# A change to a kernel

A Trainium2 kernel in raw Bass. Each change is traced through the code before it is run; then its result is given, and at the end why.

## The inputs

From the reference program:

~~~python
kernel_name = 'mk_vit_tower_cls_d1_tok_img768_r4_720362'
~~~

The reference program's inputs, by name, type and shape:

~~~text
x: float32 [16, 3, 96, 96]
cls_tok: float32 [1, 1, 192]
L0_tok_W_emb: float32 [768, 192]
L0_tok_b_emb: float32 [192]
L0_tok_pos_embedding: float32 [1, 37, 192]
L0_tok_cls_token: float32 [1, 1, 192]
L0_attn_qkv_w: float32 [576, 192]
L0_attn_out_w: float32 [192, 192]
L0_attn_anchor_q: float32 [1, 12, 192]
L0_attn_w_local: float32 []
L0_attn_w_stride: float32 []
L0_attn_w_global: float32 []
L0_ffn_Wg: float32 [192, 8]
L0_ffn_W1: float32 [8, 192, 768]
L0_ffn_b1: float32 [8, 768]
L0_ffn_W2: float32 [8, 768, 192]
L0_ffn_b2: float32 [8, 192]
~~~

## The kernel

This version passes the check below. Parts that the changes do not touch are left out, as marked.

~~~python
from contextlib import ExitStack
import numpy as np
import concourse.bass as bass
from concourse import mybir
F32 = mybir.dt.float32
F32R = mybir.dt.float32r
I32 = mybir.dt.int32
U32 = mybir.dt.uint32
ALU = mybir.AluOpType
ACT = mybir.ActivationFunctionType
AX = mybir.AxisListType
IMAGES = 16
# ... lines 13 to 19 left out
GROUPS = -(-IMAGES // PER)
# ... lines 21 to 31 left out
E, DF = 8, 768
# ... lines 33 to 35 left out
REGION = -(-TOK // SLOTS)
EXTRA = (TOP * TOK - 1) // SLOTS
TILES = E + EXTRA
EMPTY = E * REGION
PASS = DF // 2
AHEAD = 4
WARM = 30
HEAD = 128
TAIL = D - HEAD
WIDE = D + TAIL
ROW = WIDE + 2
DIRECT = GROUPS - 3
REPEATS = ((0, 1, 2), (3, 4, 5), (6, 7))
# ... lines 49 to 54 stand in the diff
def group(g):
    n = min(PER, IMAGES - PER * g)
    return g * GTOK, n * SEQ, n
CONSTS = {
    "ident": (128, 128),
    "band": (GTOK + 1, GTOK),
    "blk": (HALF, HALF),
    "ablk": (HA, HALF),
    "parity": (HALF, 2),
    "pair": (HALF, TW),
    "vmask": (GTOK, 2 * PER),
    "strided": (GTOK, GTOK),
    "tri": (GTOK, E * E),
# ... lines 68 to 115 left out
def build(nc, x, cls_tok, w_emb, b_emb, pos_emb, cls0, qkv_w, out_w, anchor_q, w_loc, w_str, w_glo,
# ... lines 117 to 120 left out
    with ExitStack() as ctx:
# ... lines 122 to 127 left out
        psum = ctx.enter_context(nc.psum_tensor("ps", [128, 8, 512], F32))
        ps = [psum[:, i, :] for i in range(8)]
# ... lines 130 to 137 left out
        ones = sb("ones", [128, 256])
# ... lines 139 to 177 left out
        qktok = sb("qktok", [GTOK + 1, KS, 2 * D])
# ... lines 179 to 241 left out
        before = const("before")
# ... lines 243 to 252 left out
        w1_in = sem("w1_in")
# ... lines 254 to 291 left out
        dv = sem("dv")
# ... lines 293 to 301 left out
        dv_embedded = sem("dv_embedded")
        dv_moments = sem("dv_moments")
        dv_features = sem("dv_features")
# ... lines 305 to 308 left out
        dv_windows = sem("dv_windows")
        dv_h2 = sem("dv_h2")
        dv_top = sem("dv_top")
        dv_logits = sem("dv_logits")
        dv_places = sem("dv_places")
# ... lines 314 to 337 left out
        ac_exp = sem("ac_exp")
        ac_v = sem("ac_v")
        ac_keys_turned = sem("ac_keys_turned")
        ac_local_queries = sem("ac_local_queries")
        ac_strided_queries = sem("ac_strided_queries")
        ac_global_queries = sem("ac_global_queries")
        ac_from_anchors = sem("ac_from_anchors")
# ... lines 345 to 379 left out
        def halves_of(bank, n):
            return bank.rearrange("p (i t) -> p i t", i=2)[:, :, 0:n]
# ... lines 382 to 389 left out
        def attention_over(engine):
            engine.wait_ge(pe_heads, GROUPS)
        @block.sync
        def _(sp):
# ... lines 394 to 413 left out
            for e in range(0, E, 2):
                sp.dma_start(w1s[:, e:e + 2, 0], w1[e:e + 2, 0:HEAD].rearrange("e p f -> p e f")).then_inc(w1_in, 16)
                sp.dma_start(w1s[0:TAIL, e:e + 2, 1], w1[e:e + 2, HEAD:D].rearrange("e p f -> p e f")).then_inc(w1_in, 16)
# ... lines 417 to 431 left out
            attention_over(sp)
# ... lines 433 to 454 left out
            for g in range(GROUPS):
                t0, n, _ = group(g)
                sp.wait_ge(dv_first, g + 1)
                sp.dma_start(sums[t0:t0 + n, :], first[0:n, g, :]).then_inc(sums_in, 16)
            for e in REPEATS[2]:
                repeat_high(e)
            sp.wait_ge(dv_tab, 1)
            for j in range(NS, TILES):
                sp.wait_ge(pe_tile_turned, j - NS + 1)
                sp.wait_ge(added, 16 * (j - NS + 1))
                load_tile(j)
            sp.wait_ge(added, 16 * TILES)
            flat = out.rearrange("b s d -> (b s) d")
            sp.dma_start(flat.rearrange("(q r) c -> q (r c)", q=IMAGES),
                         sums[0:TOK].rearrange("(q r) c -> q (r c)", q=IMAGES)).then_inc(out_done, 16)
            sp.wait_ge(out_done, 16)
        @block.tensor
        def _(pe):
# ... lines 473 to 478 stand in the diff
            def turn_patches(k):
                for wh in range(2):
                    u = 2 * k + wh
                    if wh:
                        pe.wait_ge(ac_patch_rows, k // 2 + 1)
                    else:
                        pe.wait_ge(dv_patch_rows, k // 2 + 1)
                    if u >= 4:
                        pe.wait_ge(ac_patches if wh else dv_patches, k - 1)
                    for w in range(3):
                        last = pe.transpose(ps[u % 4][:, w * ROWS:(w + 1) * ROWS],
                                            xr[:, 3 * wh + w, 8 * k:8 * k + 8, :].rearrange("p y x -> p (y x)"),
                                            ident[0:ROWS, 0:ROWS])
                    last.then_inc(pe_patch_turned, 1)
            def embed_part(g, k):
                t0, n, _ = group(g)
                ins = pe.matmul(ps[6 + g % 2][0:n, 0:D], xT[:, k, t0:t0 + n], wemb[:, k, :],
# ... lines 496 to 506 left out
            for k in range(KCH):
                turn_patches(k)
                if k == 1:
                    hold_clock(ps[4], 10)
                if k >= 2:
                    first_parts(k - 2)
                if k == 3:
                    hold_clock(ps[4], 4)
# ... lines 515 to 531 left out
            def turn_anchors():
# ... lines 533 to 541 left out
                for i in range(2):
                    anchors = aqT[:, i].rearrange("p h d -> p (h d)")
                    pe.transpose(ps[5][0:HALF, i * HA:(i + 1) * HA], anchors, ident[0:HA, 0:HA])
                    last = pe.matmul(ps[5][0:GTOK, 160 + i * HALF:160 + (i + 1) * HALF], ones[0:HA, 0:GTOK], anchors,
                                     start=True, stop=True)
                last.then_inc(pe_weights_turned, 1)
            def embed(g):
                pe.wait_ge(dv_embedded, g - 1)
                for k in range(KCH):
                    embed_part(g, k)
            def xhat_turn(g):
                t0, n, _ = group(g)
                pe.wait_ge(ac_xhat, g + 1)
                if g >= 4:
                    pe.wait_ge(dv_embedded, GROUPS)
# ... lines 557 to 564 left out
            hold_clock(ps[1], 2)
            xhat_turn(0)
            hold_clock(ps[1], 2)
            def project_qkv(g):
                t0, n, _ = group(g)
# ... lines 570 to 575 left out
                elif g == 1:
                    pe.wait_ge(dv_features, 1)
                if g >= 1:
                    pe.wait_ge(ac_keys_turned, g)
                for i in range(2):
                    k = HALF + 1 - i
                    last = pe.matmul(ps[2][0:n, 0:2 * D], xhT[0:k, i, t0:t0 + n], wT[0:k, i, 0:2 * D],
                                     start=(i == 0), stop=(i == 1))
                last.then_inc(pe_qk, 1)
                for i in range(2):
                    last = pe.matmul(ps[3][0:n, 0:D], xhT[0:HALF, i, t0:t0 + n], wT[0:HALF, i, 2 * D:3 * D],
                                     start=(i == 0), stop=(i == 1))
                last.then_inc(pe_v, 1)
# ... lines 589 to 595 stand in the diff
            def outputs(g, i):
                t0, n, imgs = group(g)
                w = n
                pe.wait_ge(dv_keys_values, g + 1)
                pe.wait_ge(dv_windows, 2 * g + 2)
                pe.wait_ge(gp_head_values, 2 * (g + 1))
                pe.wait_ge(ac_from_anchors, g + 1)
                if g >= 1:
                    pe.wait_ge(ac_heads, g)
                else:
                    pe.wait_ge(ac_xhat_turned, GROUPS)
                for a in range(2):
                    for r in range(PAIRS):
                        hh = i * HH + 2 * r + a
                        pe.matmul(ps[7][TW * r:TW * (r + 1), i * GTOK:i * GTOK + w], vexp[0:n, g % 2, hh, :],
                                  at[0:n, g % 2, hh, 0:w], start=(a == 0), stop=False, skip_group_check=True)
                for kind in range(2):
                    for b in range(imgs):
                        cols = slice(b * SEQ, (b + 1) * SEQ)
                        for r in range(PAIRS):
                            rows = slice(TW * r, TW * (r + 1))
                            last = pe.matmul(ps[7][rows, i * GTOK + b * SEQ:i * GTOK + (b + 1) * SEQ],
                                             kvb[rows, g % 2, i, kind * PER + b, :], qx[rows, g % 2, kind, i, cols],
                                             start=False, stop=(kind == 1 and b == imgs - 1), skip_group_check=True)
                if i == 1:
                    last.then_inc(pe_heads, 1)
            def key_sums(g):
                t0, n, _ = group(g)
                pe.wait_ge(dv_features, g + 1)
                if g >= 1:
                    pe.wait_ge(dv_key_sums, g)
                else:
# ... lines 628 to 633 stand in the diff
                t0, n, imgs = group(g)
                pe.wait_ge(ac_v, g + 1)
                for i in range(2):
                    keys = ktok[0:n, g % KS, i * HALF:(i + 1) * HALF]
                    c = i * (GTOK + PER)
                    pe.transpose(ps[3][0:HALF, c:c + n], keys, ident[0:n, 0:n])
                    last = pe.matmul(ps[3][0:HALF, c + n:c + n + imgs], keys, vmask[0:n, PER:PER + imgs], start=True, stop=True)
                last.then_inc(pe_keys_turned, 1)
            def turn_queries(g):
                t0, n, imgs = group(g)
                pe.wait_ge(dv_queries, g + 1)
                pe.wait_ge(dv_features, min(g + 2, GROUPS))
                for kind in range(2):
                    for i in range(2):
                        c = (2 * kind + i) * GTOK
                        last = pe.transpose(ps[2][0:HALF, c:c + n], qsc[0:n, g % 2, kind, i * HALF:(i + 1) * HALF],
                                            ident[0:n, 0:n])
# ... lines 651 to 658 stand in the diff
                last.then_inc(pe_queries_turned, 1)
            def through_anchors(g):
                t0, n, imgs = group(g)
                pe.wait_ge(ac_global_queries, g + 1)
                pe.wait_ge(ac_keys_turned, g + 1)
                if g == 0:
# ... lines 665 to 672 stand in the diff
                for i in range(2):
                    last = pe.matmul(ps[0][0:HA, 256 + i * PER:256 + i * PER + imgs], aq[:, i, :], kT[:, g % 3, i, n:n + imgs],
                                     start=True, stop=True)
                last.then_inc(pe_on_anchors, 1)
            def keys_values(g):
                n = group(g)[1]
                pe.wait_ge(gp_masked_values, 2 * (g + 1))
                if g >= 1:
                    pe.wait_ge(dv_windows, 2 * g)
                for i in range(2):
                    for r in range(PAIRS):
                        c = i * HALF + r * TW
                        last = pe.matmul(ps[5][TW * r:TW * (r + 1), i * KV:(i + 1) * KV], ktok[0:n, g % KS, c:c + TW],
                                         vm[0:n, g % 2, i, r].rearrange("p k c -> p (k c)"), start=True, stop=True)
                last.then_inc(pe_keys_values, 1)
            def scores(g, i):
                t0, n, _ = group(g)
                if i == 0:
                    pe.wait_ge(ac_keys_turned, g + 1)
# ... lines 692 to 699 stand in the diff
                    pe.wait_ge(dv_windows, 2 * g + 1)
                for r in range(PAIRS):
                    rows = slice(TW * r, TW * (r + 1))
                    last = pe.matmul(psum[0:n, 4 + r, 0:2 * n], kT[rows, g % 3, i, 0:n], qlb[rows, g % 2, i, :, 0:n],
                                     start=True, stop=True)
                last.then_inc(pe_scores, 1)
            def from_anchors(g):
                t0, n, _ = group(g)
                pe.wait_ge(dv_anchored, g + 1)
                for i in range(2):
                    last = pe.matmul(ps[0][0:HALF, i * GTOK:i * GTOK + n], aqT[:, i].rearrange("p h d -> p (h d)"),
                                     qas[:, g % 2, i, 0:n], start=True, stop=True)
                last.then_inc(pe_from_anchors, 1)
# ... lines 713 to 719 stand in the diff
                    last = pe.transpose(ps[1][0:HALF, i * GTOK:i * GTOK + n],
                                        row[0:n, g, 0, i * HALF:(i + 1) * HALF], ident[0:n, 0:n])
                last.then_inc(pe_x2_turned, 1)
            def logits(g):
                t0, n, _ = group(g)
                pe.wait_ge(ac_x2_turned, g + 1)
                for i in range(2):
                    last = pe.matmul(ps[1][0:n, 256:256 + E], x2T[:, g % 2, i, 0:n], wgs[:, i, :],
                                     start=(i == 0), stop=(i == 1))
                last.then_inc(pe_logits, 1)
# ... lines 730 to 736 stand in the diff
                pe.matmul(ps[4][0:n, 0:E], ones[0:GTOK, 0:n], run[:, g, :], start=False, stop=True).then_inc(pe_places, 1)
            def turn_combine(gs):
                pe.wait_ge(dv_combine, gs[-1] + 1)
                if gs[0] == 0:
                    pe.wait_ge(dv_windows, 2 * GROUPS)
                else:
                    pe.wait_ge(ac_combine_turned, 1)
                for g in gs:
                    n = group(g)[1]
                    last = pe.transpose(ps[5][0:E, (g - gs[0]) * GTOK:(g - gs[0]) * GTOK + n], comb[0:n, g, :], ident[0:n, 0:n])
                last.then_inc(pe_combine_turned, 1)
            def output_biases(gs):
                pe.wait_ge(ac_combine_turned, 1 if gs[0] == 0 else 2)
                if gs[0] == 0:
                    pe.wait_ge(dv_windows, 2 * GROUPS)
                    pe.wait_ge(ac_heads, GROUPS)
                else:
                    pe.wait_ge(dv_places, GROUPS)
                for g in gs:
# ... lines 756 to 836 stand in the diff
                    pe.wait_ge(dv_x_low, j - 1)
                pe.transpose(ps[j % 2][:, 0:SLOTS], xs[:, j % NS, 0:HEAD], ident)
                pe.transpose(ps[j % 2][:, SLOTS:2 * SLOTS],
                             xs[:, j % NS, HEAD:WIDE],
                             ident).then_inc(pe_tile_turned, 1)
            def of_expert(weights, expert):
                return weights[:, bass.ds(expert, 1)].rearrange("p e f -> p (e f)")
            def hidden(j, expert):
                pe.wait_ge(ac_x_high, j + 1)
                pe.wait_ge(dv_x_low, j + 1)
                for c in range(2):
                    if j >= 1:
# ... lines 849 to 912 left out
        def _(ve):
            links = [0]
            def link(ins):
                links[0] += 1
                ins.then_inc(dv, 1)
                ve.wait_ge(dv, links[0])
            ve.memset(ones[:], 1.0).then_inc(dv_one, 1)
# ... lines 920 to 958 left out
            def embedded(g):
                n = group(g)[1]
                ve.wait_ge(pe_embedded, g + 1)
                ve.tensor_tensor(h[0:n, g, :], ps[6 + g % 2][0:n, 0:D], hbase[0:n, :], ALU.add).then_inc(dv_embedded, 1)
                ve.wait_ge(dv_embedded, g + 1)
                moments(g, n, h[0:n, g, :])
            embedded(0)
            embedded(1)
            blend_from_largest()
            def features(g):
                t0, n, _ = group(g)
                src = ps[2][0:n, 0:2 * D]
                ve.wait_ge(pe_qk, g + 1)
                ve.wait_ge(ac_exp, g + 1)
# ... lines 973 to 986 stand in the diff
                link(ve.reciprocal(den[0:n], den[0:n]))
                if g >= 2:
                    ve.wait_ge(pe_queries_turned, 2 * (g - 1))
                ve.tensor_tensor(qsc[0:n, g % 2].rearrange("p a (h d) -> p a h d", d=HD),
                                 qtok[0:n, g % KS, :].rearrange("p (h d) -> p h d", d=HD).unsqueeze(1).broadcast_to([n, 3, HEADS, HD]),
                                 den[0:n].unsqueeze(3).broadcast_to([n, 3, HEADS, HD]), ALU.mult).then_inc(dv_queries, 1)
            def over_anchors(g):
                t0, n, imgs = group(g)
                r = reca[:, g % 2, :, 0:imgs]
                ve.wait_ge(pe_on_anchors, g + 1)
                link(ve.tensor_scalar(r, ps[0][0:HA, 256:256 + 2 * PER].rearrange("p (i b) -> p i b", i=2)[:, :, 0:imgs],
                                      EPS_DEN, None, ALU.max))
# ... lines 999 to 1012 left out
            def windows(g, i):
                t0, n, _ = group(g)
                ve.wait_ge(pe_scores, 2 * g + i + 1)
                ve.tensor_tensor(at[0:n, g % 2, HH * i:HH * (i + 1), 0:n].rearrange("p (r a) s -> p r a s", a=2),
                                 psum[0:n, 4:7, 0:2 * n].rearrange("p r (a s) -> p r a s", a=2),
                                 bandw[0:n, 0:n].unsqueeze(1).unsqueeze(1).broadcast_to([n, PAIRS, 2, n]),
                                 ALU.mult).then_inc(dv_windows, 1)
            def residual(g):
                t0, n, _ = group(g)
                ve.wait_ge(pe_projected, g + 1)
                ve.tensor_tensor(h[0:n, g, :], ps[0][0:n, 0:D], h[0:n, g, :], ALU.add).then_inc(dv_h2, 1)
                ve.wait_ge(dv_h2, g + 1)
                moments(g, n, h[0:n, g, :])
            def take_logits(g):
                n = group(g)[1]
                ve.wait_ge(pe_logits, g + 1)
                ve.tensor_copy(logit[0:n, g, :], ps[1][0:n, 256:256 + E]).then_inc(dv_logits, 1)
                ve.wait_ge(dv_logits, g + 1)
            def take_places(g):
                n = group(g)[1]
                ve.wait_ge(pe_places, g + 1)
                ve.tensor_copy(slot[0:n, g, :], ps[4][0:n, 0:E]).then_inc(dv_places, 1)
                ve.wait_ge(dv_places, g + 1)
            def route(g, found):
# ... lines 1037 to 1040 left out
                if g >= DIRECT:
                    search.then_inc(dv_logits, 1)
                    ve.wait_ge(dv_logits, g + 1)
# ... lines 1044 to 1051 left out
            def route_kept(g):
                route(g, logit[0:group(g)[1], g, :])
            def route_direct(g):
                ve.wait_ge(pe_logits, g + 1)
                route(g, ps[1][0:group(g)[1], 256:256 + E])
            def shares(g):
                n = group(g)[1]
                ve.wait_ge(ac_weight_exp, g + 1)
                link(ve.tensor_scalar(share[0:n, g, 1:2], share[0:n, g, 0:1], 1.0, None, ALU.add))
                link(ve.reciprocal(row[0:n, g, 0, WIDE:WIDE + 1], share[0:n, g, 1:2]))
                ve.wait_ge(gp_row, g + 1)
                link(ve.tensor_tensor(row[0:n, g, 1, WIDE:WIDE + 1], row[0:n, g, 0, WIDE:WIDE + 1], share[0:n, g, 0:1], ALU.mult))
            def send(g, placed):
                n = group(g)[1]
                choose = ve.tensor_tensor(pick[0:n], sel[0:n, g], placed.unsqueeze(1).broadcast_to([n, TOP, E]), ALU.mult)
                if g >= DIRECT:
                    choose.then_inc(dv_places, 1)
                    ve.wait_ge(dv_places, g + 1)
# ... lines 1070 to 1072 left out
                    ve.tensor_reduce(index[0:n, g, :], pick[0:n], AX.X, ALU.add).then_inc(dv_row, 1)
            def send_kept(g):
                send(g, slot[0:group(g)[1], g, :])
            def send_direct(g):
                ve.wait_ge(pe_places, g + 1)
                send(g, ps[4][0:group(g)[1], 0:E])
            def combine(g):
                n = group(g)[1]
                link(ve.tensor_scalar(part[0:n], sel[0:n, g, 0, :], row[0:n, g, 0, WIDE:WIDE + 1], None, ALU.mult))
                ve.scalar_tensor_tensor(comb[0:n, g, :], sel[0:n, g, 1, :], row[0:n, g, 1, WIDE:WIDE + 1], part[0:n],
                                        ALU.mult, ALU.add).then_inc(dv_combine, 1)
                ve.wait_ge(dv_combine, g + 1)
            ve.wait_ge(gp_route_zero, 3)
# ... lines 1086 to 1092 stand in the diff
                    blend_masks()
# ... lines 1094 to 1143 stand in the diff
            send_direct(GROUPS - 1)
            combine(GROUPS - 1)
            attention_over(ve)
            link(ve.tensor_scalar(xend[TAIL:BIAS_LO], ones[TAIL:BIAS_LO, 0:2].unsqueeze(2).broadcast_to([BIAS_LO - TAIL, 2, SLOTS]),
                                  0.0, None, ALU.mult))
            for r in (TAIL, BIAS_LO):
                link(ve.tensor_copy(xend[r:r + 1], ones[r:r + 1, 0:2].unsqueeze(2).broadcast_to([1, 2, SLOTS])))
            def weights_low(e):
                ve.wait_ge(ac_w1_high, e + 1)
                ve.tensor_tensor(w1lo[:, e, 0], w1s[:, e, 0], w1hi[:, e, 0].bitcast(F32), ALU.subtract)
                ve.tensor_tensor(w1lo[0:TAIL, e, 1], w1s[0:TAIL, e, 1], w1hi[0:TAIL, e, 1].bitcast(F32),
                                 ALU.subtract).then_inc(dv_w1_low, 1)
            ve.wait_ge(pe_counts, 1)
# ... lines 1157 to 1160 left out
            count, start, end, rest = (tiles[:, k, :] for k in range(4))
            link(ve.tensor_tensor(full[:], counts[:].unsqueeze(2).broadcast_to([1, E, REGION - 1]),
                                  const("full").rearrange("p (e r) -> p e r", e=E), ALU.is_gt))
            link(ve.tensor_reduce(count, full[:], AX.X, ALU.add))
            link(ve.tensor_tensor(ge[:, 0, 0:E, :], count.unsqueeze(1).broadcast_to([1, E, E]),
                                  tri[0:1].rearrange("p (a b) -> p a b", a=E), ALU.mult))
            link(ve.tensor_reduce(start, ge[:, 0, 0:E, :], AX.X, ALU.add))
            link(ve.tensor_tensor(end, start, count, ALU.add))
            link(ve.tensor_scalar(rest, count, -1.0, float(REGION), ALU.mult, ALU.add))
# ... lines 1170 to 1186 left out
            for g in range(GROUPS):
                t0, n, _ = group(g)
# ... lines 1189 to 1205 left out
        def _(ac):
# ... lines 1207 to 1226 left out
            def root(g, layer):
                t0, n, _ = group(g)
                u = GROUPS * layer + g + 1
                ac.wait_ge(dv_moments, u)
                ac.activation(rstd[0:n, g:g + 1], mv[0:n, g, 1:2], ACT.Ln, bias=epsv[0:n, 0:1]).then_inc(ac_log, 1)
                ac.activation(shift[0:n, g, 0:1], mv[0:n, g, 0:1], ACT.Copy, scale=-1.0).then_inc(ac_mean, 1)
                ac.wait_ge(ac_log, u)
                ac.activation(rstd[0:n, g:g + 1], rstd[0:n, g:g + 1], ACT.Exp, scale=-0.5).then_inc(ac_root, 1)
                ac.wait_ge(ac_root, u)
                ac.wait_ge(ac_mean, u)
                ac.activation(shift[0:n, g, 1:2], shift[0:n, g, 0:1], ACT.Copy, scale=rstd[0:n, g:g + 1]).then_inc(ac_shift, 1)
                ac.wait_ge(ac_shift, u)
                dst, done = (xn[0:n, g, :], ac_xhat) if layer == 0 else (row[0:n, g, 0, 0:D], ac_x2)
                ac.activation(dst, h[0:n, g, :], ACT.Identity, scale=rstd[0:n, g:g + 1], bias=shift[0:n, g, 1:2]).then_inc(done, 1)
            def xhat_out(g):
                t0, n, _ = group(g)
                ac.wait_ge(pe_xhat_turned, g + 1)
                ac.activation(xhT[0:HALF, :, t0:t0 + n],
# ... lines 1245 to 1252 left out
            root(0, 0)
# ... lines 1254 to 1256 left out
            root(1, 0)
# ... lines 1258 to 1265 left out
            def heads_out(g):
                t0, n, _ = group(g)
                ac.wait_ge(pe_heads, g + 1)
                if g >= 2:
                    ac.wait_ge(pe_projected, g - 1)
                ac.activation(oT[:, g % 2, :, 0:n],
                              ps[7][0:HALF, 0:2 * GTOK].rearrange("p (i t) -> p i t", i=2)[:, :, 0:n], ACT.Copy).then_inc(ac_heads, 1)
            def spread(g):
                t0, n, imgs = group(g)
# ... lines 1275 to 1287 left out
                ac.activation(qgT[:, g % 2, :, 0:n],
                              ps[1][0:HALF, 0:2 * GTOK].rearrange("p (i t) -> p i t", i=2)[:, :, 0:n], ACT.Copy).then_inc(ac_global_queries, 1)
            def weight(g):
                t0, n, _ = group(g)
                ac.wait_ge(dv_top, g + 1)
                ac.activation(share[0:n, g, 0:1], top[0:n, g, 0:1], ACT.Exp, bias=top[0:n, g, 1:2],
                              scale=-1.0).then_inc(ac_weight_exp, 1)
            def x2_out(g):
                t0, n, _ = group(g)
                ac.wait_ge(pe_x2_turned, g + 1)
                if g >= 2:
                    ac.wait_ge(pe_logits, g - 1)
                ac.activation(x2T[:, g % 2, :, 0:n],
                              ps[1][0:HALF, 0:2 * GTOK].rearrange("p (i t) -> p i t", i=2)[:, :, 0:n],
                              ACT.Copy).then_inc(ac_x2_turned, 1)
            patches_over(ac)
            def combine_out(c):
                lo, hi = 4 * c * GTOK, (4 * GTOK, TOK)[c]
                ac.wait_ge(pe_combine_turned, c + 1)
                ac.activation(cT[:, lo:hi], ps[5][0:E, 0:hi - lo], ACT.Copy).then_inc(ac_combine_turned, 1)
# ... lines 1308 to 1314 stand in the diff
                    if t - 1 >= 3:
                        ac.wait_ge(pe_scores, 2 * (t - 3))
                    ac.activation(kT[:, (t - 1) % 3, :, 0:n + imgs],
# ... lines 1318 to 1343 stand in the diff
                    ac.wait_ge(pe_from_anchors, g + 1)
# ... lines 1345 to 1352 stand in the diff
                    if t >= 1:
                        ac.wait_ge(dv_features, t)
                    ac.activation(qkexp[0:n, :], ps[2][0:n, 0:2 * D], ACT.Exp, bias=epsv[0:n, 1:2]).then_inc(ac_exp, 1)
                    ac.wait_ge(pe_v, t + 1)
# ... lines 1357 to 1362 stand in the diff
                    root(2, 0)
# ... lines 1364 to 1373 stand in the diff
                ac.wait_ge(pe_tile_turned, j + 1)
                if j >= 2:
                    ac.wait_ge(pe_hidden, 2 * (j - 1))
                ac.activation(xhi[:, j % 2], ps[j % 2][:, 0:2 * SLOTS].rearrange("p (i t) -> p i t", i=2), ACT.Copy)
                ac.activation(xend[0:TAIL, j % 2, :], ps[j % 2][0:TAIL, SLOTS:2 * SLOTS], ACT.Copy).then_inc(ac_x_high, 1)
            def weigh(j):
                ac.wait_ge(pe_answers, j + 1)
                if j >= 2:
                    ac.wait_ge(added, 16 * (j - 1))
                ac.activation(ys[:, j % 2, :], ps[6 + j % 2][:, 0:D], ACT.Copy,
                              scale=xs[:, j % NS, WIDE:WIDE + 1]).then_inc(ac_answers, 1)
            weights_high(5)
            combine_out(1)
            tokens_high(0)
            tokens_high(1)
            for j in range(TILES):
# ... lines 1390 to 1397 left out
                if j + 6 < E:
                    weights_high(j + 6)
# ... lines 1400 to 1405 left out
        def _(po):
# ... lines 1407 to 1446 left out
            for g in range(GROUPS):
                t0, n, imgs = group(g)
# ... lines 1449 to 1505 left out
~~~

## The check

Each version is built for the chip and then run in the instruction-level simulator with its race detector on. The run must end, and the outputs must be finite and agree with the reference within bounds. A version can fail by a data race, a semaphore race, a deadlock, NaN or inf, wrong values, a read of memory that it has not written, or a refusal by the build. The simulator fills memory that was never written with NaN and refuses most reads of bytes that still belong to an earlier tile.

## Change 1, to the kernel above

~~~diff
--- before.py
+++ after.py
@@ -49,6 +49,19 @@
 BIAS_LO = 96
 END = BIAS_LO + 1
 NS = 6
+FILL = (
+    (0, 0, 0, 0, 0, 0, 0),
+    (0, 0, 0, 0, 0, 0, 0),
+    (2, 0, 0, 0, 0, 0, 0),
+    (0, 3, 0, 1, 1, 0, 0),
+    (0, 1, 0, 1, 0, 0, 0),
+    (0, 1, 0, 1, 0, 0, 0),
+    (0, 1, 0, 1, 1, 1, 1),
+    (1, 2, 1, 1, 1, 1, 1),
+    (2, 2, 1, 1, 1, 1, 1),
+    (1, 0, 1, 2, 2, 1, 1),
+)
+TAIL_FILL = (3, 1, 5, 14)
 EPS_LN = 1e-5
 EPS_DEN = 1e-6
 ROWS = IMAGES * GRID
@@ -473,6 +486,9 @@
             def hold_clock(bank, count):
                 for _ in range(count):
                     pe.matmul(bank[:, 0:128], ones[:, 0:128], ones[:, 0:128], start=True, stop=True)
+            def hold_aside(count, bank=ps[7]):
+                for _ in range(count):
+                    pe.matmul(bank[96:128, 0:256], ones[:, 0:32], ones[:], start=True, stop=True)
             pe.wait_ge(dv_one, 1)
             hold_clock(ps[4], WARM)
             pe.wait_ge(ident_in, 16)
@@ -589,7 +605,7 @@
             def project_out(g):
                 t0, n, _ = group(g)
                 pe.wait_ge(ac_heads, g + 1)
-                pe.wait_ge(ac_from_anchors, min(g + 2, GROUPS))
+                pe.wait_ge(ac_from_anchors, g + 1)
                 for i in range(2):
                     last = pe.matmul(ps[0][0:n, 0:D], oT[:, g % 2, i, 0:n], woT[:, i, :], start=(i == 0), stop=(i == 1))
                 last.then_inc(pe_projected, 1)
@@ -628,6 +644,8 @@
                     pe.wait_ge(ac_weights, 6)
                 if g >= 3:
                     pe.wait_ge(dv_windows, 2 * (g - 2))
+                if g >= 5:
+                    pe.wait_ge(dv_places, g - 4)
                 pe.matmul(ps[4][0:n, 0:D], band[:, 0:n], ktok[:, g % KS, :], start=True, stop=True)
                 pe.matmul(ps[4][0:n, D:2 * D], strided[0:n, 0:n], ktok[0:n, g % KS, :], start=True, stop=True).then_inc(pe_key_sums, 1)
             def turn_keys(g):
@@ -651,8 +669,8 @@
                 last.then_inc(pe_queries_turned, 1)
                 if g == 0:
                     pe.wait_ge(ac_xhat_turned, 4)
-                if g >= 4:
-                    pe.wait_ge(dv_logits, g - 3)
+                if g >= 3:
+                    pe.wait_ge(dv_logits, g - 2)
                 for i in range(2):
                     last = pe.transpose(ps[1][0:HALF, i * GTOK:i * GTOK + n], qsc[0:n, g % 2, 2, i * HALF:(i + 1) * HALF],
                                         ident[0:n, 0:n])
@@ -665,8 +683,8 @@
                     pe.wait_ge(ac_xhat_turned, 3)
                 if g >= 1:
                     pe.wait_ge(ac_from_anchors, g)
-                if g >= 2:
-                    pe.wait_ge(dv_h2, g - 1)
+                if g >= 1:
+                    pe.wait_ge(dv_h2, g)
                 for i in range(2):
                     pe.matmul(ps[0][0:HA, i * GTOK:i * GTOK + n], aq[:, i, :], qgT[:, g % 2, i, 0:n],
                               start=True, stop=True)
@@ -692,8 +710,8 @@
                     pe.wait_ge(ac_local_queries, g + 1)
                     pe.wait_ge(dv_keys_values, g + 1)
                     pe.wait_ge(dv_key_sums, min(g + 3, GROUPS))
-                    if g >= 4:
-                        pe.wait_ge(dv_places, g - 3)
+                    if g >= 3:
+                        pe.wait_ge(dv_places, g - 2)
                     if g == 0:
                         pe.wait_ge(dv_embedded, GROUPS)
                 else:
@@ -713,7 +731,7 @@
             def x2_turn(g):
                 t0, n, _ = group(g)
                 pe.wait_ge(ac_x2, g + 1)
-                pe.wait_ge(ac_global_queries, min(g + 4, GROUPS))
+                pe.wait_ge(ac_global_queries, min(g + 3, GROUPS))
                 if g >= 1:
                     pe.wait_ge(dv_logits, g)
                 for i in range(2):
@@ -730,7 +748,7 @@
             def places(g):
                 t0, n, _ = group(g)
                 pe.wait_ge(dv_both, 2 * g + 1)
-                pe.wait_ge(dv_windows, 2 * min(g + 4, GROUPS))
+                pe.wait_ge(dv_windows, 2 * min(g + 3, GROUPS))
                 if g >= 1:
                     pe.wait_ge(dv_places, g)
                 pe.matmul(ps[4][0:n, 0:E], before[0:n, 0:n], both[0:n, g, :], start=True, stop=False)
@@ -756,81 +774,69 @@
                     t0, n, _ = group(g)
                     pe.matmul(ps[(6, 7, 4)[g // 2]][0:n, (g % 2) * 256:(g % 2) * 256 + D], cT[:, t0:t0 + n], b2s[:],
                               start=True, stop=True).then_inc(pe_out_bias, 1)
-            for t in range(GROUPS + 5):
-                if t == 3:
+            for t in range(GROUPS + 4):
+                if t == 2:
+                    pe.wait_ge(dv_embedded, 4)
+                if t == 4:
                     pe.wait_ge(wg_in, 32)
-                if 0 <= t - 3 < GROUPS:
-                    through_anchors(t - 3)
-                    keys_values(t - 3)
-                if t == 2:
-                    hold_clock(ps[5], 4)
                 if 0 <= t - 1 < GROUPS:
                     key_sums(t - 1)
                     turn_keys(t - 1)
+                hold_aside(FILL[t][0])
+                if 0 <= t - 3 < GROUPS:
+                    keys_values(t - 3)
                 if 1 <= t < 4:
                     xhat_turn(t + 1)
-                if t == GROUPS + 2:
-                    pe.wait_ge(ac_keys_turned, GROUPS)
-                    hold_clock(ps[3], 4)
-                if t == GROUPS + 3:
-                    hold_clock(ps[3], 3)
                 if 0 <= t - 4 < GROUPS:
-                    outputs(t - 4, 0)
-                if t == GROUPS + 3:
-                    hold_clock(ps[3], 1)
-                    x2_turn(GROUPS - 2)
-                    hold_clock(ps[3], 3)
-                    places(GROUPS - 3)
+                    project_out(t - 4)
+                if 0 <= t - 3 < GROUPS:
+                    through_anchors(t - 3)
+                hold_aside(FILL[t][1])
                 if 0 <= t - 3 < GROUPS:
                     scores(t - 3, 0)
                 if 0 <= t - 2 < GROUPS:
                     turn_queries(t - 2)
                 if t == 3:
                     xhat_turn(5)
-                if 0 <= t - 4 < GROUPS:
-                    outputs(t - 4, 1)
-                if t == GROUPS + 4:
-                    hold_clock(ps[3], 8)
+                hold_aside(FILL[t][2])
                 if 0 <= t - 3 < GROUPS:
                     from_anchors(t - 3)
-                if t - 5 == GROUPS - 1 or 0 <= t - 5 < GROUPS - 2:
-                    x2_turn(t - 5)
-                if t == GROUPS + 2:
-                    hold_clock(ps[3], 4)
+                hold_aside(FILL[t][3])
                 if 0 <= t - 3 < GROUPS:
                     scores(t - 3, 1)
-                if t >= GROUPS + 3:
-                    hold_clock(ps[3], 1)
-                if 0 <= t - 5 < GROUPS:
-                    logits(t - 5)
-                if t == GROUPS + 3:
-                    hold_clock(ps[3], 1)
-                if 0 <= t - 6 < GROUPS - 3:
-                    places(t - 6)
+                hold_aside(FILL[t][4])
                 if 0 <= t - 4 < GROUPS:
-                    project_out(t - 4)
-                if t == GROUPS + 3:
-                    hold_clock(ps[3], 2)
-                    places(GROUPS - 2)
-                    turn_combine(range(4))
+                    x2_turn(t - 4)
                 if 1 <= t < GROUPS - 3:
                     embed(t + 3)
                 if t < GROUPS:
                     project_qkv(t)
+                hold_aside(FILL[t][5])
+                if 0 <= t - 4 < GROUPS:
+                    logits(t - 4)
+                if 0 <= t - 3 < GROUPS:
+                    outputs(t - 3, 0)
+                    outputs(t - 3, 1)
+                if 0 <= t - 5 < GROUPS - 1:
+                    places(t - 5)
+                hold_aside(FILL[t][6])
+                if t == GROUPS + 3:
+                    turn_combine(range(4))
                 if t == 0:
                     turn_anchors()
                     xhat_turn(1)
                     embed(2)
                     embed(3)
-            hold_clock(ps[3], 6)
+            hold_aside(TAIL_FILL[0])
             places(GROUPS - 1)
             pe.wait_ge(dv_both, 2 * GROUPS)
             pe.matmul(ps[0][0:1, 0:E], ones[0:GTOK, 0:1], run[:, GROUPS, :], start=True, stop=True).then_inc(pe_counts, 1)
             output_biases(range(4))
+            hold_aside(TAIL_FILL[1], ps[3])
             turn_combine(range(4, GROUPS))
-            hold_clock(ps[3], 3)
+            hold_aside(TAIL_FILL[2], ps[3])
             output_biases(range(4, GROUPS))
-            hold_clock(ps[3], 6)
+            hold_aside(TAIL_FILL[3], ps[3])
             def turn_tokens(j):
                 pe.wait_ge(xs_in[j % NS], 16 * (j // NS + 1))
                 if j >= 2:
@@ -973,14 +979,19 @@
                 if g >= KS:
                     ve.wait_ge(pe_keys_values, g - KS + 1)
                 ve.scalar_tensor_tensor(qktok[0:n, g % KS, :], src, 1.0, qkexp[0:n, :], ALU.max, ALU.min).then_inc(dv_features, 1)
-            def scaled_queries(g):
-                t0, n, _ = group(g)
+            query_links = {}
+            def query_products(g):
+                t0, n, _ = group(g)
+                ve.wait_ge(dv_features, g + 1)
                 ve.tensor_tensor(prod[0:n, 2, :], qtok[0:n, g % KS, :], aqs[0:n, :], ALU.mult).then_inc(dv, 1)
                 links[0] += 1
+                query_links[g] = links[0]
                 ve.wait_ge(pe_key_sums, g + 1)
                 ve.tensor_tensor(prod[0:n, 0:2, :], ps[4][0:n, 0:2 * D].rearrange("p (a c) -> p a c", a=2),
                                  qtok[0:n, g % KS, :].unsqueeze(1).broadcast_to([n, 2, D]), ALU.mult).then_inc(dv_key_sums, 1)
-                ve.wait_ge(dv, links[0])
+            def scaled_queries(g):
+                n = group(g)[1]
+                ve.wait_ge(dv, query_links[g])
                 ve.wait_ge(dv_key_sums, g + 1)
                 link(ve.tensor_reduce(den[0:n], prod[0:n].rearrange("p a (h d) -> p a h d", d=HD), AX.X, ALU.add))
                 link(ve.tensor_scalar(den[0:n], den[0:n], EPS_DEN, None, ALU.max))
@@ -1086,7 +1097,7 @@
             ve.wait_ge(consts_in, 16)
             ve.wait_ge(gp_ktok_one, 1)
             patches_over(ve)
-            for t in range(GROUPS + 5):
+            for t in range(GROUPS + 4):
                 if t == 1:
                     ve.wait_ge(ac_anchor_sum, 1)
                 if t == 2:
@@ -1094,50 +1105,50 @@
                 if t == 3:
                     turning_over(ve)
                     embedding_over(ve)
+                if 0 <= t - 1 < GROUPS:
+                    query_products(t - 1)
                 if 0 <= t - 3 < GROUPS:
                     own_blocks(t - 3)
+                if 0 <= t - 4 < GROUPS:
+                    residual(t - 4)
+                if 0 <= t - 3 < GROUPS:
                     over_anchors(t - 3)
+                if 0 <= t - 3 < GROUPS:
+                    windows(t - 3, 0)
+                    windows(t - 3, 1)
+                if 0 <= t - 5 < DIRECT:
+                    route_kept(t - 5)
                 if 0 <= t - 1 < GROUPS:
                     scaled_queries(t - 1)
-                if 0 <= t - 3 < GROUPS:
-                    windows(t - 3, 0)
-                if 0 <= t - 6 < DIRECT:
-                    route_kept(t - 6)
-                if 0 <= t - 3 < GROUPS:
-                    windows(t - 3, 1)
-                if 0 <= t - 7 < DIRECT - 1:
-                    shares(t - 7)
-                    send_kept(t - 7)
-                    combine(t - 7)
-                if t == GROUPS + 3:
+                if 0 <= t - 6 < DIRECT - 1:
+                    shares(t - 6)
+                    send_kept(t - 6)
+                    combine(t - 6)
+                if t < GROUPS:
+                    features(t)
+                if 0 <= t - 4 < DIRECT:
+                    take_logits(t - 4)
+                if 0 <= t - 5 < DIRECT:
+                    take_places(t - 5)
+                if t == GROUPS + 1:
+                    route_direct(GROUPS - 3)
+                    shares(DIRECT - 1)
+                    send_kept(DIRECT - 1)
+                    combine(DIRECT - 1)
+                if t == GROUPS + 2:
                     shares(GROUPS - 3)
                     send_direct(GROUPS - 3)
                     combine(GROUPS - 3)
                     route_direct(GROUPS - 2)
+                if t == GROUPS + 3:
                     shares(GROUPS - 2)
-                if 0 <= t - 4 < GROUPS:
-                    residual(t - 4)
-                if 0 <= t - 5 < DIRECT:
-                    take_logits(t - 5)
-                if t == GROUPS + 2:
-                    route_direct(GROUPS - 3)
-                if t == GROUPS + 3:
                     send_direct(GROUPS - 2)
                     combine(GROUPS - 2)
-                if 0 <= t - 6 < DIRECT:
-                    take_places(t - 6)
-                if t == GROUPS + 2:
-                    shares(DIRECT - 1)
-                    send_kept(DIRECT - 1)
-                    combine(DIRECT - 1)
-                if t < GROUPS:
-                    features(t)
                 if 1 <= t < GROUPS - 3:
                     embedded(t + 3)
                 if t == 0:
                     blend()
                     embedded(2)
-                if t == 0:
                     embedded(3)
             route_direct(GROUPS - 1)
             shares(GROUPS - 1)
@@ -1308,7 +1319,7 @@
             def weights_high(e):
                 ac.activation(w1hi[:, e, 0], w1s[:, e, 0], ACT.Copy)
                 ac.activation(w1hi[0:TAIL, e, 1], w1s[0:TAIL, e, 1], ACT.Copy).then_inc(ac_w1_high, 1)
-            for t in range(GROUPS + 5):
+            for t in range(GROUPS + 4):
                 if 0 <= t - 1 < GROUPS:
                     t0, n, imgs = group(t - 1)
                     ac.wait_ge(pe_keys_turned, t)
@@ -1318,26 +1329,16 @@
                                   ps[3][0:HALF, 0:2 * (GTOK + PER)].rearrange("p (i t) -> p i t", i=2)[:, :, 0:n + imgs], ACT.Copy).then_inc(ac_keys_turned, 1)
                 if 1 <= t < 4:
                     xhat_out(t + 1)
+                if t == GROUPS + 2:
+                    weight(GROUPS - 3)
+                if t == GROUPS + 3:
+                    weight(GROUPS - 2)
+                if 0 <= t - 4 < GROUPS:
+                    root(t - 4, 1)
                 if 0 <= t - 2 < GROUPS:
                     spread(t - 2)
                 if t == 3:
                     xhat_out(5)
-                if t == GROUPS + 3:
-                    weight(GROUPS - 3)
-                    x2_out(GROUPS - 2)
-                if 0 <= t - 4 < GROUPS:
-                    heads_out(t - 4)
-                if t == GROUPS + 3:
-                    attention_over(ac)
-                    ac.wait_ge(w1_in, 16 * E)
-                    weights_high(0)
-                    weight(GROUPS - 2)
-                    root(GROUPS - 1, 1)
-                    combine_out(0)
-                    x2_out(GROUPS - 1)
-                    weight(GROUPS - 1)
-                if 0 <= t - 5 < GROUPS - 2:
-                    x2_out(t - 5)
                 if 0 <= t - 3 < GROUPS:
                     g = t - 3
                     t0, n, imgs = group(g)
@@ -1345,8 +1346,10 @@
                     if g >= 2:
                         ac.wait_ge(pe_heads, g - 1)
                     ac.activation(qx[:, g % 2, 1, :, 0:n], halves_of(ps[0][0:HALF, 0:2 * GTOK], n), ACT.Copy).then_inc(ac_from_anchors, 1)
-                if 0 <= t - 6 < GROUPS - 3:
-                    weight(t - 6)
+                if 0 <= t - 4 < GROUPS:
+                    x2_out(t - 4)
+                if 0 <= t - 5 < GROUPS - 3:
+                    weight(t - 5)
                 if t < GROUPS:
                     t0, n, _ = group(t)
                     ac.wait_ge(pe_qk, t + 1)
@@ -1357,6 +1360,8 @@
                     if t >= 3:
                         ac.wait_ge(gp_head_values, 2 * (t - 2))
                     ac.activation(vtok[0:n, t % 3, :], ps[3][0:n, 0:D], ACT.Copy).then_inc(ac_v, 1)
+                if 0 <= t - 3 < GROUPS:
+                    heads_out(t - 3)
                 if t == 0:
                     anchors_out()
                     xhat_out(1)
@@ -1364,10 +1369,15 @@
                     turning_over(ac)
                 if t + 3 < GROUPS:
                     root(t + 3, 0)
-                if 0 <= t - 4 < GROUPS - 1:
-                    root(t - 4, 1)
-                if t >= GROUPS + 3:
-                    weights_high(t - GROUPS - 2)
+                if t == GROUPS + 2:
+                    attention_over(ac)
+                    ac.wait_ge(w1_in, 16 * E)
+                    weights_high(0)
+                if t == GROUPS + 3:
+                    combine_out(0)
+                    weight(GROUPS - 1)
+                    weights_high(1)
+                    weights_high(2)
             weights_high(3)
             weights_high(4)
             def tokens_high(j):
~~~

### Trace

1. The hunks, in order.
- FILL (10 rows of 7) and TAIL_FILL are new constants.
- hold_aside writes `bank[96:128, 0:256]`, by default in ps[7].
- project_out waits ac_from_anchors g+1.
- key_sums gains dv_places g-4 for g>=5 (bank 4).
- turn_queries waits dv_logits g-2 from g=3 (bank 1).
- through_anchors waits dv_h2 g from g=1 (bank 0).
- scores waits dv_places g-2 from g=3 (banks 4-6).
- x2_turn waits ac_global_queries min(g+3); places waits dv_windows 2*min(g+3).
- The PE loop is reordered over GROUPS+4 trips, and fills go to ps[7] or ps[3].
- The DVE query work splits into query_products and scaled_queries (prod, dv).
- The DVE and ACT loops are reordered.

2. Size of the loop. FILL has 10 rows and the loop runs GROUPS+4 trips. GROUPS is `-(-IMAGES // PER)`, and the old REPEATS, range(4) and ps[(6,7,4)[g//2]] fit GROUPS=6. FILL[t] then runs t=0..9, and DIRECT=3. FILL is never indexed past its end.

3. hold_aside operands. lhsT is ones[:, 0:32] (K=128, M=32) and the moving operand is ones[:] with 256 columns. The output is 32 partitions from 96, 1 KiB in one bank. The Trainium skill's TensorE page allows a column start of 96. ones is written under dv_one, which PE waits for first. Legal.

4. Does a fill collide with, or clear bits of, live ps[7] data? heads_out reads `ps[7][0:HALF]`. HALF is 96: three pairs of TW=32 rows fill it, that is quadrants 0-2. The fill is quadrant 3. For t=6, FILL[6][6]=1 runs right after outputs(3), while ACT may read partitions 0-95. The skill's PSUM page says that different quadrants of one bank can be accessed together and that start clears only the written quadrants. Embed output stays in rows 0:n, n<=GTOK. At t=2 PE also waits dv_embedded 4. Fills in ps[3] are likewise beside the turned keys' rows 0:96, and the V read there is behind PE's wait on `ac_v`. No collision, by quadrant or by wait.

5. Bank 0. For g, from_anchors(g) is at t=g+3, and project_out(g) at g+4 waits `ac_from_anchors, g + 1`, so ACT has read it. Then through_anchors(g+1) in the same trip waits dv_h2 g+1, which is residual(g). DVE runs residual(t-4) before over_anchors(t-3), so t=4 is: project_out(0), residual(0), through_anchors(1), over_anchors(1). No cycle. At t=9 only project_out(5) remains, and pe_counts follows dv_both 12, after residual(5).

6. Bank 1. turn_queries(g) at t=g+2 must follow the reading of logits(t-5).
- t=5, g=3: waits dv_logits 1, given by take_logits(0) at t=4.
- t=7, g=5: waits dv_logits 3, given at t=6.
- x2_turn(t-4) waits ac_global_queries t-1, which is spread(t-2), fed by turn_queries(t-2) earlier in the trip.
- It also waits dv_logits t-4. At t=8 that is 4, from route_direct(3) at DVE t=7; at t=9 it is 5, from route_direct(4) at t=8.

logits follows ac_x2_turned. Each reader is waited for.

7. Bank 4. places(p) runs at t=p+5. Next is t=6: key_sums(5) waits dv_places 1, and take_places(0) is at t=5. scores(3,0) also waits 1, scores(4,0) at t=7 waits 2, and scores(5,0) at t=8 waits 3. places(0) at t=5 waits dv_windows 6, covering scores(2). places(3) at t=8 waits 12, and windows(5) runs at DVE t=8 ahead of send_direct(3). key_sums(3) at t=4 waits dv_windows 2, and scores(0) is the only earlier use. Ordered everywhere.

8. ps[7] and ps[5]. outputs(0) moves to t=3, where xhat_turn(5) has just run; it waits `ac_xhat_turned, GROUPS`, and ACT does xhat_out(5) before the anchor copy. The bank of xhat_turn(4) and (5) is left out, but both wait dv_embedded 6. For g>=1 outputs waits ac_heads g, given by heads_out(g-1) a trip earlier. keys_values(g) waits dv_windows 2g, also from a trip earlier.

9. Double buffers. at[g%2] is rewritten by windows(g) after pe_scores; outputs(g-2) is at t=g+1, before scores(g) at g+3. kvb is behind pe_keys_values in the same way. oT waits pe_projected g-1, reached at t=g+2. kT slot (t-1)%3 waits pe_scores 2*(t-3), and through_anchors(t-4) is ahead of those scores. These distances grew or held.

10. prod and dv. query_products(t-1) writes prod at the start of the trip; the last reader, tensor_reduce in scaled_queries(t-2), was a link. It increments dv without waiting and records the count. Could a later link be met by the wrong increment? If prod's count is v, the next link waits v+1, which needs both. All dv increments shown come from DVE. The read is covered. features(t) comes after and writes another qktok slot unless KS is 1, and has its pe_keys_values wait.

11. Deadlock, middle trip t=4. PE: key_sums(3), turn_keys(3), keys_values(1), project_out(0), through_anchors(1), scores(1,0), turn_queries(2), from_anchors(1), scores(1,1), x2_turn(0), qkv(4), logits(0), outputs(1). ACT: keys(3), root(0,1), spread(2), anchors(1), x2_out(0), exp(4), v(4), heads_out(1). DVE: products(3), own(1), residual(0), anchors(1), windows(1), scaled(3), features(4), take_logits(0). Each wait points earlier in its chain.

12. Late trips. At t=7 DVE does route_kept(2), take_places(2), route_direct(3), shares(2). places(2) needs dv_both 5 and dv_windows 10, both earlier; weight(2) needs only dv_top 3. At t=8 weight(3) uses dv_top 4 from t=7, and outputs(5) gives pe_heads 6 before attention_over(ac). At t=9 weight(4) uses route_direct(4). places(4) feeds send_direct(4); turn_combine(0..3) needs dv_combine 4 from t=8. weight(5) sits after combine_out(0) and waits route_direct(5), whose logits(5) are already on PE. No loop.

13. Startup and overlays. wg_in moves to t=4, the first trip with logits. weights_high(0) stays behind pe_heads 6 and w1_in. The GpSimd loop and spread's own waits are left out; nothing printed sets them against the new order.

14. The weighing: no printed line gives a fault. The riskiest new access is the ps[7] fill beside heads_out's read, closed by `bank[96:128, 0:256]` against `ps[7][0:HALF...]`. The remaining doubt is in the left-out waits and in whether the detector works by quadrant. The forecast is a pass.

Verdict before the run: it passes the check (chance of passing: 80 in 100).

### Result

The version passed the check.

## Why change 1 passed

A near version failed with a data race:

~~~text
RaceCondition: Single-core race (core 0)
READ(qktok) without proper synchronization with prior op WRITE(qktok) which is DVE instruction #72, but this READ is only synchronized with DVE instructions through #70.
Prior Instruction I-3467 : DVE TensorScalarPtr wait:S[ac_exp]>=4 out=[dt.float32@qktok_set+1152:[[1536, 114], [1, 384]]] in=[dt.float32@ps_set+1024:[[4096, 114], [1, 384]], 1, dt.float32@qkexp_set:[[384, 114], [1, 384]]] op0=AluOpType.max reverse0=False op1=AluOpType.min reverse1=False apply_transpose=False is_tensor_scalar_addr=False is_scalar_tensor_tensor=True is_tensor_tensor_scan=False negate_second_output=False  update:S[dv_features]++1
[cut]
~~~

From that version to this one:

~~~diff
--- before.py
+++ after.py
@@ -983,4 +983,5 @@
             def query_products(g):
                 t0, n, _ = group(g)
+                ve.wait_ge(dv_features, g + 1)
                 ve.tensor_tensor(prod[0:n, 2, :], qtok[0:n, g % KS, :], aqs[0:n, :], ALU.mult).then_inc(dv, 1)
                 links[0] += 1
~~~

The weakest place is the DVE read of `qtok` at the head of a trip. `query_products(t - 1)` now comes first in the trip, close behind the `features(t - 1)` that wrote `qktok`.

The near version lacks only `ve.wait_ge(dv_features, g + 1)`. Its message names the write with `wait:S[ac_exp]>=4`, which is `features(3)`; offset 1152 is slot 3 of 384 elements in a 1536-element row. The reader is cut. It is likely the `prod[0:n, 2, :]` multiply of `query_products(3)` at t=4.

In trips 1 and 2, `embedded` follows `features` with a wait on `dv_embedded`, and at t=4 and t=5 `take_logits` follows with a wait on `dv_logits`. After `features(3)` at t=3 nothing follows, so the message finds the read ordered only through #70, not #72. The old loop ran `over_anchors(1)`, whose `link` waits on a later DVE increment, before `scaled_queries(3)`. The moved read lost that cover, and the added wait for count 4 restores it.

The rule comes from the message and from the Trainium skill's VectorE page: queue order and the DRAIN do not make a same-engine read-after-write safe. Whether `qtok` values would be stale on a chip was not run.

Bank 7 also holds: `xhat_turn(4)` waits `dv_embedded` 6 before the first fill of t=3.

The trace in hindsight. The forecast was right, but no step tested the read that the near version breaks. Step 1 leaves the added `dv_features` wait out of its list, and step 10 checks `prod` and the write of another `qktok` slot, not the read of `qtok`.

Step 2: `REPEATS` is no evidence for GROUPS=6; it lists expert numbers 0 to 7 and covers `E = 8`. The message's 114 rows and `(6, 7, 4)[g // 2]` agree with 6.

Step 4: "runs right after outputs(3)" is false; `places(1)` stands between.

Step 7: "scores(0) is the only earlier use" is false; `key_sums(0)` to `key_sums(2)` used bank 4 too, covered by `dv_key_sums`.

Step 9: "These distances grew or held" is false for `oT`; from `project_out(g-2)` to `heads_out(g)` fell from two trips to one.

Step 4 also rested embed's rows on n<=GTOK, yet the message prints 114 rows, which reach quadrant 3; waits close that. Steps 10, 12 and 13 lean on left-out lines. The pass settles step 14's doubts for the simulator.

To carry over. When a DVE read moves to the head of a loop trip, look for a completion wait that covers the last DVE write of its operand in every trip, especially trips where the conditional work between them drops out.
